# A change to a kernel

A Trainium2 kernel in raw Bass. Each change is traced through the code before it is run; then its result is given, and at the end why.

## The inputs

The reference program's inputs, by name, type and shape:

~~~text
L0_attn_a_x: float32 [2, 512, 256]
L0_attn_a_w_qkv: float32 [5120, 256]
L0_attn_a_w_o: float32 [256, 2048]
L0_attn_a_q_norm_w: float32 [128]
L0_attn_a_q_norm_b: float32 [128]
L0_attn_a_k_norm_w: float32 [128]
L0_attn_a_k_norm_b: float32 [128]
L0_attn_b_Wq: bfloat16 [256, 256]
L0_attn_b_bq: bfloat16 [256]
L0_attn_b_Wk: bfloat16 [256, 64]
L0_attn_b_bk: bfloat16 [64]
L0_attn_b_Wv: bfloat16 [256, 64]
L0_attn_b_bv: bfloat16 [64]
L0_attn_b_Wo: bfloat16 [256, 256]
L0_ffn_router_w: float32 [64, 256]
L0_ffn_router_bias: float32 [64]
L0_ffn_gate_w: float32 [64, 64, 256]
L0_ffn_up_w: float32 [64, 64, 256]
L0_ffn_down_w: float32 [64, 256, 64]
L0_ffn_sh_gate_w: float32 [2, 256, 256]
L0_ffn_sh_up_w: float32 [2, 256, 256]
L0_ffn_sh_down_w: float32 [2, 256, 256]
~~~

## The kernel

This version passes the check below. Parts that the changes do not touch are left out, as marked.

~~~python
from contextlib import ExitStack
import numpy as np
import concourse.bass as bass
from concourse import mybir
F32 = mybir.dt.float32
BF16 = mybir.dt.bfloat16
U32 = mybir.dt.uint32
ACT = mybir.ActivationFunctionType
ALU = mybir.AluOpType
AX = mybir.AxisListType.X
ds = bass.ds
P = 128
B, S, D = 2, 512, 256
N = B * S
NT = N // P
ST = S // P
KT = D // P
LN_EPS, HEAD_EPS = 1e-5, 1e-6
H, KV, HD = 16, 4, 128
REP = H // KV
QC, KC = REP * HD, HD
COLS = QC + 2 * KC
LAG = REP + 1
# ... lines 24 to 27 left out
BCOLS = QK + BKV * BD
SPLITS = 8
QUADS = B * BKV
# ... lines 31 to 39 left out
FT = SF // P
FAR = 4096.0
HUGE = 3e38
SCORE_AT = [2 * S - P, 2 * S, S, 0]
TURNED_AT = [0, S, 2 * S, 2 * S - P]
WIDE = 2 * S + 2 * P
IN_BANK = [[3], [2, 0], [1]]
NB = len(IN_BANK)
def program(nc, t, out):
    with ExitStack() as ctx:
        def sb(name, shape, dt=F32, stack=ctx):
            return stack.enter_context(nc.sbuf_tensor(name, shape, dt))
        def sem(name):
            return ctx.enter_context(nc.semaphore(name))
        ps = ctx.enter_context(nc.psum_tensor("ps", [P, 8, 512], F32))
        wide = ps[:, 4:7, :].rearrange("p a b -> p (a b)")
        x = sb("x_res", [P, NT, D])
        xn = sb("xn", [P, NT, D])
        xnT = sb("xnT", [P, KT, N])
        ident = sb("ident", [P, P])
        identb = sb("identb", [P, P], BF16)
        maskb = sb("maskb", [P, S], BF16)
        half = sb("half", [P, 8])
        ln_st = sb("ln_st", [P, NT, 6])
        ln_mv = sb("ln_mv", [P, NT, 2])
        ln_ve = sb("ln_ve", [P, NT])
        ln_rs = sb("ln_rs", [P, NT])
        in_a = ExitStack()
        sums = sb("sums", [P, 2, ST], F32, in_a)
        negmax = sb("negmax", [P, 2, ST], F32, in_a)
        rinv = sb("rinv", [P, ST], F32, in_a)
        wo = sb("w_o", [P, H, D], F32, in_a)
        oT = sb("oT", [P, H, B, S], F32, in_a)
        wq = sb("w_qkv_a", [P, 2, KT, COLS], F32, in_a)
        wg = sb("w_gate", [P, KT, QC], F32, in_a)
        cosf = sb("cosf", [P, ST, HD], F32, in_a)
        sinf = sb("sinf", [P, ST, HD], F32, in_a)
        nvec = sb("nvec", [P, 4, HD], F32, in_a)
        rotA = sb("rotA", [P, 2, ST, HD], F32, in_a)
        rotB = sb("rotB", [P, 2, ST, HD], F32, in_a)
        biasT = sb("biasT", [P, 2, S], F32, in_a)
        nq = sb("nq", [P, REP + 1, HD], F32, in_a)
        ma = sb("ma", [P, REP + 1, HD], F32, in_a)
        mb = sb("mb", [P, REP + 1, HD], F32, in_a)
        hst = sb("hst", [P, REP + 1, 6], F32, in_a)
        hmv = sb("hmv", [P, REP + 1, 2], F32, in_a)
        hve = sb("hve", [P, REP + 1], F32, in_a)
        hneg = sb("hneg", [P, REP + 1], F32, in_a)
        hgo = sb("hgo", [P, 1], F32, in_a)
        hrs = sb("hrs", [P, REP + 1], F32, in_a)
        hnm = sb("hnm", [P, REP + 1], F32, in_a)
# ... lines 91 to 97 stand in the diff
        low = ExitStack()
        lg = sb("lg", [P, NT, E], F32, low)
        lb = sb("lb", [P, NT, E], F32, low)
        ex = sb("ex", [P, NT, E], F32, low)
# ... lines 102 to 130 left out
        hup = xg[:].rearrange("p g d -> p (g d)").rearrange("p (c s) -> p c s", s=S)
        low.close()
        low = ExitStack()
        bqkv = sb("b_qkv_rows", [P, B, BKV * (BREP + 1), ST, BD], F32, low)
# ... lines 135 to 138 left out
        bqkT = sb("b_qkT", [P, 3, BREP + 1, S], BF16, low)
# ... lines 140 to 143 left out
        bo = sb("b_o", [P, 2, S], F32, low)
        low.close()
        boN = xnT[:].rearrange("p k n -> p (k n)").rearrange("p (b n c) -> p b n c", b=B, n=ST)
        boT = xn[:].rearrange("p n d -> p (n d)").rearrange("p (b k s) -> p b k s", b=B, k=KT)
# ... lines 148 to 151 left out
        bmxT = at_wd[:, RING * WIDE:RING * WIDE + S].bitcast(BF16).rearrange("p (a s) -> p a s", a=2)
# ... lines 153 to 172 left out
        y_dram = nc.dram_tensor("y_rows", [SLOTS, D], F32).ap()
        ld_x = [sem(f"ld_x{i}") for i in range(2)]
        ld_id = sem("ld_id")
        ld_mask = sem("ld_mask")
# ... lines 177 to 182 stand in the diff
        half_ready = sem("half_ready")
        ln_stats = sem("ln_stats")
        ln_aggr = sem("ln_aggr")
        ln_var = sem("ln_var")
        ln_rstd = sem("ln_rstd")
        xn_ready = sem("xn_ready")
        xn_turned = sem("xn_turned")
# ... lines 190 to 196 stand in the diff
        kv_mm = sem("kv_mm")
        gate_mm = sem("gate_mm")
        gate_done = sem("gate_done")
        v_done = sem("v_done")
# ... lines 201 to 208 left out
        qk_turned = sem("qk_turned")
        qkT_done = sem("qkT_done")
# ... lines 211 to 218 left out
        oT_done = sem("oT_done")
# ... lines 220 to 289 left out
        b_rinv = sem("b_rinv")
        b_bn = sem("b_bn")
        b_ot = sem("b_ot")
        b_oc = sem("b_oc")
# ... lines 294 to 299 stand in the diff
        SMALL_HEADS = QUADS * BREP
        OUT_STEPS = (29, 30, 31, 33)
        small = ps[:, 0:NB, :].rearrange("p a b -> p (a b)")
        heads20 = lambda v: v.rearrange("p (h d) -> p h d", d=BD)
        NQ = BREP * ST
        def parts_of(slot):
            v = stack[:, slot].rearrange("p h n c d -> p (h n) c d")
            return v[:, 0:NQ], v[:, NQ:]
        TURN_AT = (0, 4, 4, 4)
        EARLY = 6
        MARKED_BY = (0, 0, 0, 1, 3, NT)
        OUT_BANK = (0, 1, 3)
        def first_bank(r):
            return 4 if r < LAG and r % 2 == 1 else 0
        def group_of(r, i):
            return r // 8 if i is None else i + r // 8
        def over_tiles(v, swapped=False):
            v = v.rearrange("p (a b) -> p a b", a=2)
# ... lines 318 to 324 stand in the diff
        def _(sp):
            sp.dma_start(x[:, 0:ST, :], t["x"][0].rearrange("(n p) d -> p n d", p=P)).then_inc(ld_x[0], 16)
            sp.dma_start(ident[:], t["ident"]).then_inc(ld_id, 16)
            sp.dma_start(wq[:, 0], t["w_qkv"][0]).then_inc(ld_wq[0], 16)
            sp.dma_start(nvec[:], t["nvec"]).then_inc(ld_const, 16)
            sp.dma_start(cosf[:], t["cosf"]).then_inc(ld_const, 16)
            sp.dma_start(sinf[:], t["sinf"]).then_inc(ld_const, 16)
            sp.dma_start(x[:, ST:NT, :], t["x"][1].rearrange("(n p) d -> p n d", p=P)).then_inc(ld_x[1], 16)
            sp.dma_start(identb[:], t["identb"]).then_inc(ld_mask, 16)
            sp.dma_start(maskb[:], t["maskb"]).then_inc(ld_mask, 16)
            for g in range(KV):
                if g >= 2:
# ... lines 337 to 350 stand in the diff
                sp.dma_start(tile[:], t[name]).then_inc(ld_sh, 16)
            sp.dma_start(wgu[:], t["w_gateup"]).then_inc(ld_gu, 16)
            sp.wait_ge(wo_mm, NT)
            sp.dma_start(wd[:], t["w_down"]).then_inc(ld_dn, 16)
            for tile, name in ((bb, "b_bias"), (bcos, "b_cos"), (bsin, "b_sin"), (pick, "b_pick")):
                sp.dma_start(tile[:], t[name]).then_inc(ld_b, 16)
            def experts(l):
                sp.wait_ge(xn_ready, (2 * l + 2) * NT)
                if l > 0:
                    for g in range(GROUPS):
                        sp.wait_ge(xg_in[g], l * 16)
                sp.dma_start(xn_dram.rearrange("(n p) d -> p n d", p=P), xn[:]).then_inc(xn_out, 16)
                for g in range(GROUPS):
                    sp.wait_ge(yg_done, l * GROUPS + g + 1)
                    sp.dma_start(y_dram[g * P:(g + 1) * P, :], yg[:, g % 2]).then_inc(y_out[g % 2], 16)
            experts(0)
            sp.wait_ge(b_pv, QUADS)
            sp.dma_start(wd[:], t["w_down"]).then_inc(ld_dn, 16)
            experts(1)
            for n in range(0, NT, 2):
                sp.wait_ge(x_added, 3 * NT + n + 2)
                sp.dma_start(out.rearrange("b (n p) d -> p (b n) d", p=P)[:, n:n + 2], x[:, n:n + 2]).then_inc(stored, 16)
            sp.wait_ge(stored, NT // 2 * 16)
        @block.gpsimd
        def _(pool):
            pool.memset(half[:], -0.5).then_inc(half_ready, 1)
            pool.wait_ge(half_ready, 1)
            def ln_power(r, b):
# ... lines 379 to 386 stand in the diff
                    if r >= 1:
                        pool.wait_ge(norm_done, s * (REP + 1))
# ... lines 389 to 400 stand in the diff
                pool.memset(bv[:, :, :, BD:BD + 1], 1.0).then_inc(bv_zero, 1)
                pool.memset(bv[:, :, :, BD + 1:], 0.0).then_inc(bv_zero, 1)
                pool.memset(bz[:], 0.0).then_inc(bv_zero, 1)
                def by_cos(Q):
# ... lines 405 to 409 left out
                    pool.tensor_tensor(bt1[:, Q % 2].rearrange("p (h c) -> p h c", h=BREP + 1), rows.rearrange("p h n d -> p h (n d)"),
                                       bcos[:].unsqueeze(1).broadcast_to([P, BREP + 1, ST * BD]), ALU.mult).then_inc(b_t1, 1)
                    return rows
                def by_sin(Q, rows):
                    turned = lambda v: v.rearrange("p h n (u d) -> p (h n) u d", u=2)
                    pool.tensor_tensor(bt2[:, Q % 2].rearrange("p (h u d) -> p h u d", u=2, d=BD // 2), turned(rows)[:, :, ::-1],
                                       turned(bsin[:]), ALU.mult).then_inc(b_t2, 1)
                def rotated(Q):
                    pool.wait_ge(b_t1, Q + 1)
                    pool.wait_ge(b_t2, Q)
                    pool.tensor_tensor(bt1[:, Q % 2], bt1[:, Q % 2], bt2[:, Q % 2], ALU.add).then_inc(b_rot, 1)
# ... lines 421 to 434 left out
                def masked(u):
                    for c, at in enumerate((0, TURNED_AT[3])):
                        pool.wait_ge(b_exp, NB * u + 2 + c)
                        v = bP[:, u % RING, at:at + 2 * S] if c == 0 else bP[:, u % RING, at:at + 2 * P]
# ... lines 439 to 458 left out
            def experts(l):
                def hidden(c):
                    pool.wait_ge(sh_act, l * 8 + c + 1)
                    pool.wait_ge(sh_up, l * EARLY + c + 1)
                    at = hsh[:, c % FT, (c // FT) * S:(c // FT + 1) * S]
                    pool.tensor_tensor(at, at, hup[:, c], ALU.mult).then_inc(sh_h, 1)
                for b in range(B):
                    ln_power(2 * l + 1, b)
# ... lines 467 to 483 left out
                for n in range(NT):
# ... lines 485 to 491 left out
                    if l == 0 and n >= NT - 2:
                        ln_power(2, n - (NT - 2))
# ... lines 494 to 496 left out
        @block.scalar
        def _(act):
            def xnT_copies(r, some=range(NT // 2)):
                for c in some:
# ... lines 501 to 507 stand in the diff
                    if r >= 2:
                        act.wait_ge(rope_done, s - 1)
                    bank = first_bank(r - 1)
                    for h in range(REP + 1):
# ... lines 512 to 522 stand in the diff
                        act.wait_ge(p_turned, s - LAG)
                    for bank, tiles in enumerate(IN_BANK):
                        act.wait_ge(max_done, (s - LAG) * NB + bank + 1)
                        for i4 in tiles:
                            at = SCORE_AT[i4]
                            op = nc.scalar.activation(probs[:, at:at + (i4 + 1) * P], wide[:, at:at + (i4 + 1) * P],
                                                      ACT.Exp, bias=negmax[:, kp, i4:i4 + 1], scale=-1.0,
                                                      accum_out=sums[:, kp, i4:i4 + 1])
                        op.then_inc(exp_done, 1)
                if 1 <= r <= TILES:
                    act.wait_ge(kv_mm, s)
                    if r >= LAG + 1:
                        act.wait_ge(pv_mm, s - LAG)
                    nc.scalar.copy(vA[:, ((r - 1) // ST) % 2, (r - 1) % ST],
                                   ps[:, first_bank(r - 1) + 1, KC:2 * KC]).then_inc(v_done, 1)
                if r == 1:
# ... lines 539 to 544 stand in the diff
                        nc.scalar.copy(pT[:, a:b], wide[:, a:b]).then_inc(pT_done, 1)
            steps(act, step)
            def small_heads():
                def rows_out(c):
# ... lines 549 to 575 left out
                xnT_copies(2, (0, 1))
# ... lines 577 to 579 left out
                xnT_copies(2, (2, 3))
# ... lines 581 to 589 left out
                def exponentials(u):
                    if u >= RING:
                        act.wait_ge(b_pv, (u - RING) // BREP + 1)
                    for bank, (a, w) in enumerate(((0, S), (S, S), (2 * S, 2 * P))):
                        act.wait_ge(b_ks, NB * u + bank + 1)
                        nc.scalar.activation(bP[:, u % RING, a:a + w], wide[:, a:a + w], ACT.Exp, scale=SMALL_SCALE).then_inc(b_exp, 1)
# ... lines 596 to 603 left out
                for s in range(SMALL_HEADS + AGO):
# ... lines 605 to 607 left out
                    if h == 0 and Q >= 1 and Q <= QUADS:
# ... lines 609 to 611 left out
                        nc.scalar.copy(bmxT[:, (Q - 1) % 2], ps[:, 7, 0:S // 2].bitcast(BF16)).then_inc(b_mxT, 1)
# ... lines 613 to 621 left out
            def experts(l):
                xnT_copies(2 * l + 1)
                act.wait_ge(shifted, l + 1)
                nc.scalar.activation(ex[:], lg[:], ACT.Exp).then_inc(ex_done, 1)
                def hidden_act(c):
                    act.wait_ge(sh_mm, (l * 8 + c + 1) * 2 - 1)
                    nc.scalar.activation(hsh[:, c % FT, (c // FT) * S:(c // FT + 1) * S], ps[:, c % 2, :],
# ... lines 629 to 657 left out
        def _(dve):
            def masked_maximum(dst, scores, i4):
                return dve.tensor_tensor_reduce(out=scores, in0=scores, in1=maskb[:, S - (i4 + 1) * P:], scale=-1.0, scalar=HUGE,
                                                op0=ALU.add, op1=ALU.min, accum_out=dst)
            def ln_tile(r, n):
                if r > 0:
                    dve.wait_ge(x_added, (r - 1) * NT + n + 1)
                dve.bn_stats(ln_st[:, n], x[:, n]).then_inc(ln_stats, 1)
            def ln_moments(r, b):
                for n in range(b * ST, (b + 1) * ST):
                    dve.wait_ge(ln_stats, r * NT + n + 1)
                    dve.bn_aggr(ln_mv[:, n], ln_st[:, n]).then_inc(ln_aggr, 1)
                dve.wait_ge(ln_aggr, r * NT + (b + 1) * ST)
                at = slice(b * ST, (b + 1) * ST)
                dve.tensor_scalar(ln_ve[:, at], ln_mv[:, at, 1], LN_EPS, None, ALU.add).then_inc(ln_var, 1)
            def ln_apply(r, b):
                dve.wait_ge(ln_rstd, 2 * r + b + 1)
                for n in range(b * ST, (b + 1) * ST):
                    dve.tensor_scalar(xn[:, n], x[:, n], ln_mv[:, n, 0:1], ln_rs[:, n:n + 1], ALU.subtract,
                                      ALU.mult).then_inc(xn_ready, 1)
            def ln_behind(r, n):
                ln_tile(r, n)
                if n % ST == ST - 1:
# ... lines 681 to 705 stand in the diff
                dve.tensor_tensor(x[:, n], x[:, n], ps[:, OUT_BANK[n % len(OUT_BANK)], 0:D], ALU.add).then_inc(x_added, 1)
                ln_behind(1, n)
            def step(s, r, i=None):
                J = REP + 1
                def rotated():
# ... lines 711 to 716 left out
                    dve.tensor_tensor(plain(mb[:, 0:REP]), swapped(nq[:, 0:REP]),
                                      plain(rotB[:, 0, n:n + 1]).broadcast_to([P, REP, 2, HD // 2]), ALU.mult).then_inc(rotB_done, 1)
                    dve.tensor_tensor(plain(mb[:, REP:J]), swapped(nq[:, REP:J]), plain(rotB[:, 1, n:n + 1]),
                                      ALU.mult).then_inc(rotB_done, 1)
                    if r >= 2:
                        dve.wait_ge(rope_done, s - 1)
                    dve.tensor_tensor(ma[:, 0:REP], nq[:, 0:REP], rotA[:, 0, n:n + 1].broadcast_to([P, REP, HD]),
                                      ALU.mult).then_inc(rotA_done, 1)
                    dve.tensor_tensor(ma[:, REP], nq[:, REP], rotA[:, 1, n], ALU.mult).then_inc(rotA_done, 1)
                    dve.wait_ge(rotA_done, s * 2)
                    dve.wait_ge(rotB_done, s * 2)
                    dve.tensor_tensor(mb[:], ma[:], mb[:], ALU.add).then_inc(rope_done, 1)
                def query_moments():
# ... lines 730 to 732 left out
                    for h in range(REP):
                        dve.bn_stats(hst[:, h], ps[:, first_bank(r), h * HD:(h + 1) * HD]).then_inc(st_step, 1)
                def turned():
                    m = r - 1
                    st, n = (m // ST) % 2, m % ST
                    if r == 1:
                        dve.wait_ge(tab_ready, 2)
                    dve.wait_ge(qk_turned, s)
                    dve.tensor_tensor(kT[:, st, n * P:(n + 1) * P], ps[:, 2, 0:P], biasT[:, 1, n * P:(n + 1) * P],
                                      ALU.add).then_inc(qkT_done, 1)
                    dve.tensor_tensor(qT[:, st, :, n * P:(n + 1) * P], ps[:, 3, :].rearrange("p (h q) -> p h q", h=REP),
                                      biasT[:, 0:1, n * P:(n + 1) * P].broadcast_to([P, REP, P]), ALU.add).then_inc(qkT_done, 1)
                def key_moments():
                    dve.wait_ge(kv_mm, s + 1)
                    dve.bn_stats(hst[:, REP], ps[:, first_bank(r) + 1, 0:HD]).then_inc(st_step, 1)
# ... lines 748 to 752 left out
                    if 1 <= r < LAG:
                        dve.wait_ge(head_rs, s)
                    dve.tensor_scalar(hve[:], hmv[:, :, 1], HEAD_EPS, None, ALU.add).then_inc(st_done, 1)
                    dve.tensor_scalar(hneg[:], hmv[:, :, 0], -1.0, None, ALU.mult).then_inc(st_done, 1)
# ... lines 757 to 764 stand in the diff
                if LAG <= r < LAST - 1:
                    kp = (r - LAG) % 2
                    for bank, tiles in enumerate(IN_BANK):
                        dve.wait_ge(s_mm, (s - LAG) * NB + bank + 1)
                        for i4 in tiles:
                            at = SCORE_AT[i4]
                            op = masked_maximum(negmax[:, kp, i4:i4 + 1], wide[:, at:at + (i4 + 1) * P], i4)
                        op.then_inc(max_done, 1)
                if LAG <= r <= TILES:
                    rotated()
                if LAG <= r < LAST - 1:
# ... lines 776 to 780 left out
                    for i4 in range(ST):
                        at = SCORE_AT[i4]
                        dve.tensor_scalar(probs[:, at:at + (i4 + 1) * P], probs[:, at:at + (i4 + 1) * P],
                                          rinv[:, i4:i4 + 1], 0.5, ALU.mult, ALU.mult).then_inc(p_normed, 1)
                if r >= LAG + 1:
# ... lines 786 to 795 stand in the diff
                if LAG <= r <= TILES:
                    turned()
                if LAG <= r < TILES:
                    query_moments()
                if LAG <= r < TILES:
# ... lines 801 to 804 left out
            def small_heads():
# ... lines 806 to 808 left out
                dve.tensor_tensor(bt2[:, 0].rearrange("p (h u d) -> p h u d", u=2, d=BD // 2), turned(bqkv[:, 0, 0:BREP + 1])[:, :, ::-1],
                                  turned(bsin[:]), ALU.mult).then_inc(first_t2, 1)
                dve.wait_ge(b_t1, 1)
                dve.wait_ge(first_t2, 1)
                dve.tensor_tensor(bt1[:, 0], bt1[:, 0], bt2[:, 0], ALU.add).then_inc(first_rot, 1)
# ... lines 814 to 825 left out
                def maxima(s):
# ... lines 827 to 829 left out
                    for bank, tiles in enumerate(IN_BANK):
                        dve.wait_ge(b_s, NB * s + bank + 1)
                        for i4 in tiles:
                            at = SCORE_AT[i4]
                            op = masked_maximum(bneg[:, Q % 2, i4, h:h + 1], small[:, at:at + (i4 + 1) * P], i4)
# ... lines 835 to 851 left out
                def turned_out(Q, unit, bank):
# ... lines 853 to 856 left out
                    dve.tensor_copy(bqkT[:, Q % 3, a:b].rearrange("p h s -> p (h s)"),
                                    ps[:, bank, :].bitcast(BF16)[:, 0:(b - a) * S]).then_inc(b_qkT, 1)
                def normed(Q):
# ... lines 860 to 866 left out
                    dve.tensor_tensor(boN[:, b, :, g * BREP * BD:(g + 1) * BREP * BD].rearrange("p n (h d) -> p n h d", d=BD),
                                      rows[:, :, 0:BD].rearrange("p (n h) d -> p n h d", n=ST),
                                      brinv[:].rearrange("p (n h) -> p n h", n=ST).unsqueeze(3).broadcast_to([P, ST, BREP, BD]),
                                      ALU.mult).then_inc(b_bn, 1)
                def add_small(b, c, bank):
                    dve.wait_ge(b_wo, b * 2 + c + 1)
                    at = b * ST + 2 * c
                    dve.tensor_tensor(x[:, at:at + 2], x[:, at:at + 2], ps[:, bank, :].rearrange("p (n d) -> p n d", n=2),
                                      ALU.add).then_inc(x_added, 2)
                    for n in range(at, at + 2):
                        ln_tile(3, n)
# ... lines 878 to 891 left out
                ln_moments(3, 0)
# ... lines 893 to 895 left out
                ln_moments(3, 1)
                dve.wait_ge(b_wo, 2 * B)
                for b in range(B):
                    ln_apply(3, b)
            def experts(l):
# ... lines 901 to 913 left out
                link(dve.tensor_tensor(lb[:], bank, rbias[:].unsqueeze(1).broadcast_to([P, NT, E]), ALU.add))
# ... lines 915 to 927 left out
                link(dve.tensor_tensor(prod[:, 0:2], hot[:, 0:2], hot[:, 2:4], ALU.add))
                linked()
                dve.tensor_tensor(chosen[:], prod[:, 0], prod[:, 1], ALU.add).then_inc(chosen_done, 1)
                dve.wait_ge(ex_done, l + 1)
                link(dve.tensor_reduce(rz[:, 0], ex[:], AX, ALU.add))
# ... lines 933 to 935 left out
                link(dve.tensor_tensor(ex[:], ex[:], over_e(rz[:, 1]), ALU.mult))
# ... lines 937 to 939 left out
                dve.scalar_tensor_tensor(out=count[:], in0=chosen[:], scalar=-FAR, in1=ahead, op0=ALU.mult,
                                         op1=ALU.add).then_inc(counted, 1)
# ... lines 942 to 951 left out
                dve.scalar_tensor_tensor(out=token_of[:], in0=found[:, :, 0], scalar=float(P), in1=found_row[:],
                                         op0=ALU.mult, op1=ALU.add).then_inc(tokens_ready, 1)
                for it in range(1, GROUPS + 3):
                    if it <= GROUPS:
# ... lines 956 to 959 left out
                        for c in range(2):
                            dve.scalar_tensor_tensor(out=hg[:, g % 2, c], in0=gact[:, g % 2], scalar=parity[:, c:c + 1],
                                                     in1=ps[:, 2 + g % 2, F:2 * F], op0=ALU.mult, op1=ALU.mult).then_inc(hg_done, 1)
# ... lines 963 to 969 left out
                    if it <= 4 * TOPK:
                        linked()
                        if piece == 0:
                            link(dve.tensor_tensor(prod[:, j], hot[:, j], ex[:], ALU.mult))
                        elif piece == 1:
                            link(dve.tensor_reduce(score[:, j], prod[:, j], AX, ALU.add))
                        elif piece == 2:
                            link(dve.tensor_tensor(prod[:, j], hot[:, j], ahead, ALU.mult))
                        else:
                            link(dve.tensor_reduce(place[:, j], prod[:, j], AX, ALU.add))
                    elif it == 4 * TOPK + 1:
# ... lines 981 to 983 left out
                        link(dve.tensor_reduce(rz[:, 0], score[:].rearrange("p j n -> p n j"), AX, ALU.add))
                        linked()
                        dve.scalar_tensor_tensor(out=slot_of[:], in0=expert[:], scalar=float(CAP), in1=slot[:],
                                                 op0=ALU.mult, op1=ALU.add).then_inc(slots_ready, 1)
                        link(dve.reciprocal(rz[:, 1], rz[:, 0]))
                        link(dve.tensor_tensor(score[:], score[:], kept[:], ALU.mult))
                        linked()
                        link(dve.tensor_tensor(share[:], score[:], rz[:, 1].unsqueeze(1).broadcast_to([P, TOPK, NT]), ALU.mult))
                linked()
                assert done == (l + 1) * ROUTE, done
                for n in range(NT):
                    dve.wait_ge(sd_mm, l * NT + n + 1)
                    dve.tensor_tensor(x[:, n], x[:, n], ps[:, 4 + n % 4, 0:D], ALU.add).then_inc(sd_add, 1)
                    dve.wait_ge(rows_in[n % 2], (l * NT // 2 + n // 2 + 1) * TOPK * 16)
                    dve.wait_ge(sd_add, l * NT + n + 1)
                    for j in range(TOPK):
                        if j > 0:
                            dve.wait_ge(mixed, (l * NT + n) * (TOPK - 1) + j)
                        dve.scalar_tensor_tensor(out=x[:, n], in0=gath[:, n % 2, j], scalar=share[:, j, n:n + 1],
                                                 in1=x[:, n], op0=ALU.mult, op1=ALU.add) \
                            .then_inc(mixed if j < TOPK - 1 else x_added, 1)
                    if EARLY + n < 8:
# ... lines 1006 to 1008 left out
                        at = hsh[:, c % FT, (c // FT) * S:(c // FT + 1) * S]
                        dve.tensor_tensor(at, at, ps[:, 2 + c % 2, :], ALU.mult).then_inc(sh_late, 1)
# ... lines 1011 to 1015 left out
        @block.tensor
        def _(pe):
            def turn_xn(r, b):
                for n in range(b * ST, (b + 1) * ST):
                    pe.wait_ge(xn_ready, r * NT + n + 1)
                    for k in range(KT):
                        at = (n % 2 * KT + k) * P
                        mm = pe.transpose(ps[:, TURN_AT[r] + n // 2, at:at + P], xn[:, n, k * P:(k + 1) * P], ident[:])
                    mm.then_inc(xn_turned, 1)
            pe.wait_ge(ld_id, 16)
            turn_xn(0, 0)
            pe.wait_ge(xnT_ready, ST // 2)
            def turn_tables():
                pe.wait_ge(tab_step, 2)
                for c in range(2):
                    for n in range(ST):
                        mm = pe.transpose(ps[:, 6 + c, n * P:(n + 1) * P], bias_part[c][0][:, n], ident[:])
                    mm.then_inc(tab_turned, 1)
            def project(dst, s, r, i, a, b):
                st, n = (r // ST) % 2, r % ST
                col = st * S + n * P
                for k in range(KT):
                    if i is None:
                        w = wq[:, (r // 8) % 2, k, a:b]
                    else:
                        w = wq[:, ds((i + r // 8) % 2, 1), k, a:b].rearrange("p a b -> p (a b)")
                    mm = pe.matmul(dst, xnT[:, k, col:col + P], w, start=(k == 0), stop=(k == KT - 1))
                return mm
            def project_out(n):
                if n == 0:
                    pe.wait_ge(ld_wo, 16)
                    pe.wait_ge(oT_done, HEADS - REP)
                if n == ST:
                    pe.wait_ge(oT_done, HEADS)
                if n >= len(OUT_BANK):
                    pe.wait_ge(x_added, n - len(OUT_BANK) + 1)
                for h in range(H):
# ... lines 1053 to 1058 stand in the diff
                    project_out(ST - 1)
                if LAG <= r < LAST - 1:
                    k = r - LAG
                    st, h = (k // REP) % 2, k % REP
                    if h == 0:
# ... lines 1064 to 1069 stand in the diff
                        for i4 in tiles:
                            at = SCORE_AT[i4]
                            mm = pe.matmul(wide[:, at:at + (i4 + 1) * P], qT[:, st, h, i4 * P:(i4 + 1) * P],
                                           kT[:, st, 0:(i4 + 1) * P], start=True, stop=True)
                        mm.then_inc(s_mm, 1)
                if r >= LAG + 1:
                    st = ((r - LAG - 1) // REP) % 2
                    pe.wait_ge(pT_done, (s - LAG) * 3)
                    if r > TILES:
                        pe.wait_ge(v_done, TILES)
                    if r >= LAG + 2:
                        pe.wait_ge(oT_done, s - LAG - 1)
                    for j in range(ST):
                        mm = pe.matmul(ps[:, 7, j * P:S], vA[:, st, j], pT[:, TURNED_AT[j]:TURNED_AT[j] + S - j * P],
                                       start=(j == 0), stop=(j == ST - 1))
                    mm.then_inc(pv_mm, 1)
                if LAST - ST <= r < LAST - 1:
                    project_out(r - (LAST - ST))
                def turn_last():
# ... lines 1089 to 1096 stand in the diff
                def project_queries(s, r):
                    if r % 8 == 0:
                        g = group_of(r, i)
                        if i is None:
# ... lines 1101 to 1109 left out
                def project_keys(s, r):
                    if r >= LAG:
                        pe.wait_ge(v_done, s)
                    elif r >= 2:
                        pe.wait_ge(v_done, s - 1)
                    project(ps[:, first_bank(r) + 1, 0:2 * KC], s, r, i, QC, QC + 2 * KC).then_inc(kv_mm, 1)
                if r < LAG:
# ... lines 1117 to 1128 stand in the diff
                    if r < TILES:
                        project_queries(s, r)
                    if r <= TILES:
                        turn_last()
                    if r < TILES:
                        project_keys(s, r)
                if LAG <= r < LAST - 1:
                    pe.wait_ge(p_normed, (s - LAG + 1) * ST)
                    for i4 in range(ST):
                        for j in range(i4 + 1):
                            src = SCORE_AT[i4] + j * P
# ... lines 1140 to 1158 stand in the diff
            for b in range(B):
                turn_xn(1, b)
            def small_heads():
                def project_small(b):
                    for n in range(b * ST, (b + 1) * ST):
                        pe.matmul(ps[:, n, 0:BCOLS], ones[:], bb[:], start=True, stop=False)
                        for k in range(KT):
                            mm = pe.matmul(ps[:, n, 0:BCOLS], xnT[:, k, n * P:(n + 1) * P], wb[:, k],
                                           start=False, stop=(k == KT - 1))
                        mm.then_inc(b_mm, 1)
                def turn_unit(Q, unit, bank):
# ... lines 1170 to 1174 left out
                    for c, h in enumerate(((BREP,), (0, 1), (2, 3))[unit]):
# ... lines 1176 to 1179 left out
                turn_xn(2, 0)
                pe.wait_ge(xnT_ready, 2 * NT // 2 + ST // 2)
# ... lines 1182 to 1184 left out
                turn_xn(2, 1)
                pe.wait_ge(xnT_ready, 3 * NT // 2)
# ... lines 1187 to 1191 left out
                def query_scores(s, bank):
# ... lines 1193 to 1199 left out
                    for i4 in IN_BANK[bank]:
                        at = SCORE_AT[i4]
                        mm = pe.matmul(small[:, at:at + (i4 + 1) * P], bqkT[:, Q % 3, h, i4 * P:(i4 + 1) * P],
                                       bqkT[:, Q % 3, BREP, 0:(i4 + 1) * P], start=True, stop=True)
                    mm.then_inc(b_s, 1)
                def key_scores(u, bank):
# ... lines 1206 to 1213 left out
                    for j in ((0,), (1, 3), (2,))[bank]:
                        to = wide[:, TURNED_AT[j]:TURNED_AT[j] + S - j * P]
                        pe.matmul(to, bqkT[:, U % 3, BREP, j * P:(j + 1) * P], bqkT[:, U % 3, h, j * P:S], start=True, stop=False)
                        mm = pe.matmul(to, pick[:, h], bmxT[:, U % 2, j * P:S], start=False, stop=True)
# ... lines 1218 to 1228 left out
                def values(Q):
# ... lines 1230 to 1233 left out
                    for j in range(ST):
                        for h in range(BREP):
                            mm = pe.matmul(ps[h * 32:(h + 1) * 32, 3, j * P:S], bv[:, b * ST + j, g],
                                           bP[:, (Q * BREP + h) % RING, TURNED_AT[j]:TURNED_AT[j] + S - j * P],
                                           start=(j == 0), stop=(j == ST - 1))
                    mm.then_inc(b_pv, 1)
                def heads_turned(Q):
                    pe.wait_ge(b_ov, Q + 1)
                    for n in range(ST):
                        mm = pe.transpose(ps[:, 3, n * P:(n + 1) * P], bo[:, Q % 2, n * P:(n + 1) * P], ident[:])
                    mm.then_inc(b_nt, 1)
                def result_turned(b, k, bank):
                    pe.wait_ge(b_bn, BKV * (b + 1))
                    for n in range(ST):
                        mm = pe.transpose(ps[:, bank, n * P:(n + 1) * P], boN[:, b, n, k * P:(k + 1) * P], ident[:])
# ... lines 1249 to 1297 left out
            def experts(l):
                if l > 0:
                    for b in range(B):
                        turn_xn(3, b)
                pe.wait_ge(xnT_ready, (2 * l + 2) * NT // 2)
                if l == 0:
                    pe.wait_ge(ld_sh, 12 * 16)
                for n in range(NT):
                    for k in range(KT):
                        mm = pe.matmul(ps[:, 4, n * E:(n + 1) * E], xnT[:, k, n * P:(n + 1) * P], wr[:, k],
                                       start=(k == 0), stop=(k == KT - 1))
                mm.then_inc(r_mm, 1)
                def hidden_mm(c):
                    for bank, w in ((c % 2, wsg), (2 + c % 2, wsu)):
                        for k in range(KT):
                            mm = pe.matmul(ps[:, bank, :], w[:, k, (c % FT) * P:(c % FT + 1) * P],
                                           xnT[:, k, (c // FT) * S:(c // FT + 1) * S], start=(k == 0), stop=(k == KT - 1))
# ... lines 1315 to 1341 left out
                for it in range(GROUPS + 3):
# ... lines 1343 to 1358 left out
                    if 2 <= it <= GROUPS + 1:
# ... lines 1360 to 1363 left out
                        pe.transpose(ps[:, 4, 0:P], hg[:, g % 2].rearrange("p c f -> p (c f)"), ident[:]).then_inc(hg_turned, 1)
# ... lines 1365 to 1418 left out
        "cosf": by_tile(np.concatenate([c, c], 1)),
        "sinf": by_tile(np.concatenate([-s, s], 1)),
    }
def laid_out(i):
# ... lines 1423 to 1425 left out
    gate = w[H * HD:2 * H * HD].reshape(KV, QC, D)
# ... lines 1427 to 1436 left out
    bias = np.zeros((P, BCOLS), bw[3].dtype)
    bias[0] = np.concatenate([grouped(bw[3], bw[4]), bw[5]])
# ... lines 1439 to 1465 left out
~~~

## The check

Each version is built for the chip and then run in the instruction-level simulator with its race detector on. The run must end, and the outputs must be finite and agree with the reference within bounds. A version can fail by a data race, a semaphore race, a deadlock, NaN or inf, wrong values, a read of memory that it has not written, or a refusal by the build. The simulator fills memory that was never written with NaN and refuses most reads of bytes that still belong to an earlier tile.

## Change 1, to the kernel above

~~~diff
--- before.py
+++ after.py
@@ -91,7 +91,8 @@
         qT = sb("qT", [P, 2, REP, S], F32, in_a)
         kT = sb("kT", [P, 2, S], F32, in_a)
         vA = sb("vA", [P, 2, ST, HD], F32, in_a)
-        gate = sb("gate", [P, 2, S], F32, in_a)
+        qbias = sb("qbias", [P, 2, S], F32, in_a)
+        lnm = sb("lnm", [P, 2, ST], F32, in_a)
         pT = sb("pT", [P, WIDE], F32, in_a)
         probs = sb("probs", [P, WIDE], F32, in_a)
         in_a.close()
@@ -177,6 +178,8 @@
         ld_const = sem("ld_const")
         scaled = sem("scaled")
         bias_step = sem("bias_step")
+        ln_negated = sem("ln_negated")
+        ln_shift = sem("ln_shift")
         ld_wq = [sem(f"ld_wq{i}") for i in range(2)]
         ld_wg = sem("ld_wg")
         ld_wo = sem("ld_wo")
@@ -190,7 +193,6 @@
         xnT_ready = sem("xnT_ready")
         tab_step = sem("tab_step")
         tab_made = sem("tab_made")
-        key_step = sem("key_step")
         tab_turned = sem("tab_turned")
         tab_ready = sem("tab_ready")
         q_mm = sem("q_mm")
@@ -294,6 +296,14 @@
         b_wo = sem("b_wo")
         TILES, HEADS = 2 * KV * ST, 2 * KV * REP
         LAST = HEADS + LAG + 1
+        AHEAD = 2 * REP
+        GATES_AT = ((0, 1), (), (2, 3), (4, 5), (6, 7))
+        def gate_bank(k):
+            if k >= AHEAD:
+                return 2
+            return 2 + k if k < 2 else 6 + k % 2
+        def gated(k):
+            return oT[:, (k // (2 * REP)) * REP + k % REP, (k // REP) % 2]
         def steps(eng, body):
             for s in range(LAST):
                 body(s, s)
@@ -318,7 +328,7 @@
             v = v[:, ::-1, :] if swapped else v
             return v.unsqueeze(1).broadcast_to([P, ST, 2, HD // 2])
         halves = lambda a: a.rearrange("p n (a b) -> p n a b", a=2)
-        bias_part = [[v.rearrange("p (n d) -> p n d", d=HD) for v in (gate[:, 0], gate[:, 1])],
+        bias_part = [[v.rearrange("p (n d) -> p n d", d=HD) for v in (qbias[:, 0], qbias[:, 1])],
                      [v.rearrange("p (n d) -> p n d", d=HD) for v in (probs[:, 0:S], pT[:, 0:S])]]
         block = ctx.enter_context(nc.Block())
         @block.sync
@@ -337,14 +347,11 @@
                     sp.wait_ge(kv_mm, 8 * (g - 1))
                 if g > 0:
                     sp.dma_start(wq[:, g % 2], t["w_qkv"][g]).then_inc(ld_wq[g % 2], 16)
-                if g >= 2:
-                    sp.wait_ge(gate_mm, 8 * (g - 1))
-                if g != 1:
-                    sp.dma_start(wg[:], t["w_gate"][max(g - 1, 0)]).then_inc(ld_wg, 16)
+                if g >= 1:
+                    sp.wait_ge(gate_mm, AHEAD * g)
+                sp.dma_start(wg[:], t["w_gate"][g]).then_inc(ld_wg, 16)
                 if g == 1:
                     sp.dma_start(wo[:], t["w_o"]).then_inc(ld_wo, 16)
-            sp.wait_ge(gate_mm, 8 * (KV - 1))
-            sp.dma_start(wg[:], t["w_gate"][KV - 1]).then_inc(ld_wg, 16)
             sp.wait_ge(oT_done, HEADS)
             for tile, name in ((wsg, "w_sgate"), (wsu, "w_sup"), (wsd, "w_sdown"), (wr, "w_router"),
                                (rbias, "rbias"), (iota, "iota"), (near, "near"), (number, "number"), (nought, "nought"), (parity, "parity"), (tri, "tri"), (ones, "ones")):
@@ -379,8 +386,12 @@
                 pool.wait_ge(ln_var, 2 * r + b + 1)
                 at = slice(b * ST, (b + 1) * ST)
                 pool.tensor_tensor(ln_rs[:, at], ln_ve[:, at], half[:, at], ALU.pow).then_inc(ln_rstd, 1)
-            for b in range(B):
-                ln_power(0, b)
+            def bias_table(c):
+                for i, half_table in enumerate((cosf, sinf)):
+                    pool.tensor_tensor(halves(bias_part[c][i]), halves(half_table[:]), over_tiles(nvec[:, 2 * c + 1], i == 1), ALU.mult).then_inc(bias_step, 1)
+                pool.wait_ge(bias_step, 2 * c + 2)
+                pool.tensor_tensor(bias_part[c][0], bias_part[c][0], bias_part[c][1], ALU.add).then_inc(tab_step, 1)
+            ln_power(0, 0)
             def step(s, r, i=None):
                 if r < TILES:
                     pool.wait_ge(st_done, 2 * (s + 1))
@@ -389,12 +400,14 @@
                     pool.tensor_tensor(hrs[:], hve[:], half[:, 0:REP + 1], ALU.pow).then_inc(head_pow, 1)
                     pool.wait_ge(head_pow, s + 1)
                     pool.tensor_tensor(hnm[:], hneg[:], hrs[:], ALU.mult).then_inc(head_rs, 1)
+                if r == 0:
+                    ln_power(0, 1)
+                    pool.wait_ge(ln_rstd, 2)
+                    pool.wait_ge(ln_negated, 1)
+                    pool.tensor_tensor(lnm[:, 1], lnm[:, 0], ln_rs[:, ST:], ALU.mult).then_inc(ln_shift, 1)
+                    bias_table(1)
             pool.wait_ge(scaled, 1)
-            for c, (half_table, v) in enumerate(((cosf, nvec[:, 1]), (sinf, nvec[:, 1]))):
-                pool.tensor_tensor(halves(bias_part[0][c]), halves(half_table[:]), over_tiles(v, c == 1), ALU.mult).then_inc(bias_step, 1)
-            pool.wait_ge(bias_step, 2)
-            pool.tensor_tensor(bias_part[0][0], bias_part[0][0], bias_part[0][1], ALU.add).then_inc(tab_step, 1)
-            pool.wait_ge(tab_made, 4)
+            bias_table(0)
             steps(pool, step)
             def small_heads():
                 pool.wait_ge(x_added, 2 * NT)
@@ -501,7 +514,10 @@
                     act.wait_ge(xn_turned, r * NT + 2 * c + 2)
                     nc.scalar.copy(xnT[:, :, c * 2 * P:(c + 1) * 2 * P].rearrange("p k (n q) -> p n k q", n=2),
                                    ps[:, TURN_AT[r] + c, :].rearrange("p (n k q) -> p n k q", n=2, k=KT)).then_inc(xnT_ready, 1)
-            xnT_copies(0)
+            xnT_copies(0, (0, 1))
+            def gate_out(k):
+                act.wait_ge(gate_mm, k + 1)
+                nc.scalar.activation(gated(k), ps[:, gate_bank(k), :], ACT.Tanh, scale=0.5).then_inc(gate_done, 1)
             def step(s, r, i=None):
                 if 1 <= r <= TILES:
                     act.wait_ge(head_rs, s)
@@ -512,11 +528,11 @@
                         src = ps[:, bank, h * HD:(h + 1) * HD] if h < REP else ps[:, bank + 1, 0:HD]
                         nc.scalar.activation(nq[:, h], src, ACT.Identity, bias=hnm[:, h:h + 1],
                                              scale=hrs[:, h:h + 1]).then_inc(norm_done, 1)
-                if r >= LAG + 1:
-                    act.wait_ge(gate_mm, s - LAG)
-                    if r >= LAG + 3:
-                        act.wait_ge(oT_done, s - LAG - 2)
-                    nc.scalar.activation(gate[:, (r - LAG - 1) % 2], ps[:, 2, :], ACT.Tanh, scale=0.5).then_inc(gate_done, 1)
+                if r >= LAG + 1 and r - LAG - 1 + AHEAD < HEADS:
+                    gate_out(r - LAG - 1 + AHEAD)
+                if r == 1:
+                    for k in GATES_AT[0]:
+                        gate_out(k)
                 if LAG <= r < LAST - 1:
                     kp = (r - LAG) % 2
                     if r >= LAG + 1:
@@ -539,6 +555,14 @@
                     for c in range(2):
                         act.wait_ge(tab_turned, c + 1)
                         nc.scalar.copy(biasT[:, c], ps[:, 6 + c, :]).then_inc(tab_ready, 1)
+                    act.wait_ge(ln_shift, 1)
+                    for n in range(ST, NT):
+                        nc.scalar.activation(xn[:, n], x[:, n], ACT.Identity, bias=lnm[:, 1, n - ST:n - ST + 1],
+                                             scale=ln_rs[:, n:n + 1]).then_inc(xn_ready, 1)
+                    xnT_copies(0, (2, 3))
+                if 1 < r < LAG:
+                    for k in GATES_AT[r]:
+                        gate_out(k)
                 if LAG <= r < LAST - 1:
                     act.wait_ge(p_turned, s - LAG + 1)
                     for a, b in ((0, S), (S, 2 * S), (2 * S, WIDE)):
@@ -681,25 +705,23 @@
                     ln_moments(r, n // ST)
                 if n == NT - 2 or n == NT - 1:
                     ln_apply(r, n - (NT - 2))
-            for b in range(B):
-                dve.wait_ge(ld_x[b], 16)
-                for n in range(b * ST, (b + 1) * ST):
-                    ln_tile(0, n)
-                ln_moments(0, b)
-                if b == 0:
-                    ln_apply(0, 0)
-                    dve.wait_ge(ld_const, 3 * 16)
-                    dve.tensor_scalar(nvec[:, 0:2], nvec[:, 0:2], HD ** -0.5, None, ALU.mult).then_inc(scaled, 1)
-            ln_apply(0, 1)
+            dve.wait_ge(ld_x[0], 16)
+            for n in range(ST):
+                ln_tile(0, n)
+            ln_moments(0, 0)
+            ln_apply(0, 0)
+            dve.wait_ge(ld_const, 3 * 16)
+            dve.tensor_scalar(nvec[:, 0:2], nvec[:, 0:2], HD ** -0.5, None, ALU.mult).then_inc(scaled, 1)
             dve.wait_ge(scaled, 1)
             for c in range(2):
                 dve.tensor_tensor(halves(rotA[:, c]), halves(cosf[:]), over_tiles(nvec[:, 2 * c]), ALU.mult).then_inc(tab_made, 1)
                 dve.tensor_tensor(halves(rotB[:, c]), halves(sinf[:]), over_tiles(nvec[:, 2 * c], True), ALU.mult).then_inc(tab_made, 1)
-            def key_bias():
-                for c, table in enumerate((cosf, sinf)):
-                    dve.tensor_tensor(halves(bias_part[1][c]), halves(table[:]), over_tiles(nvec[:, 3], c == 1), ALU.mult).then_inc(key_step, 1)
-                dve.wait_ge(key_step, 2)
-                dve.tensor_tensor(bias_part[1][0], bias_part[1][0], bias_part[1][1], ALU.add).then_inc(tab_step, 1)
+            def second_half():
+                dve.wait_ge(ld_x[1], 16)
+                for n in range(ST, NT):
+                    ln_tile(0, n)
+                ln_moments(0, 1)
+                dve.tensor_scalar(lnm[:, 0], ln_mv[:, ST:, 0], -1.0, None, ALU.mult).then_inc(ln_negated, 1)
                 dve.wait_ge(tab_made, 4)
             def add_output(n):
                 dve.wait_ge(wo_mm, n + 1)
@@ -757,8 +779,8 @@
                 if r < LAG:
                     query_moments()
                     key_moments()
-                    if r == 1:
-                        key_bias()
+                    if r == 0:
+                        second_half()
                     if r >= 1:
                         rotated()
                         turned()
@@ -786,10 +808,7 @@
                     k = r - LAG - 1
                     dve.wait_ge(pv_mm, s - LAG)
                     dve.wait_ge(gate_done, s - LAG)
-                    g, h = group_of(k, i), k % REP
-                    dst = oT[:, g * REP + h, (k // REP) % 2] if i is None else \
-                        oT[:, ds(g * REP + h, 1), (k // REP) % 2].rearrange("p a b -> p (a b)")
-                    dve.scalar_tensor_tensor(out=dst, in0=gate[:, k % 2], scalar=1.0, in1=ps[:, 7, :], op0=ALU.add,
+                    dve.scalar_tensor_tensor(out=gated(k), in0=gated(k), scalar=1.0, in1=ps[:, 7, :], op0=ALU.add,
                                              op1=ALU.mult).then_inc(oT_done, 1)
                 if r >= LAST - ST + 1:
                     add_output(r - (LAST - ST + 1))
@@ -1053,6 +1072,16 @@
                     mm = pe.matmul(ps[:, OUT_BANK[n % len(OUT_BANK)], 0:D], oT[:, h, n // ST, (n % ST) * P:(n % ST + 1) * P],
                                    wo[:, h], start=(h == 0), stop=(h == H - 1))
                 mm.then_inc(wo_mm, 1)
+            def project_gate(k):
+                if k % AHEAD == 0:
+                    pe.wait_ge(ld_wg, 16 * (k // AHEAD + 1))
+                if k % REP == 0 and k == REP:
+                    pe.wait_ge(xnT_ready, NT // 2)
+                st, h = (k // REP) % 2, k % REP
+                for c in range(KT):
+                    mm = pe.matmul(ps[:, gate_bank(k), :], wg[:, c, h * HD:(h + 1) * HD], xnT[:, c, st * S:(st + 1) * S],
+                                   start=(c == 0), stop=(c == KT - 1))
+                mm.then_inc(gate_mm, 1)
             def step(s, r, i=None):
                 J = REP + 1
                 if r == LAST - 1:
@@ -1064,6 +1093,7 @@
                         pe.wait_ge(qkT_done, 2 * (s - 1))
                     if r == LAG:
                         pe.wait_ge(v_done, s - 1)
+                        pe.wait_ge(gate_done, AHEAD)
                     for bank, tiles in enumerate(IN_BANK):
                         if r >= LAG + 1:
                             pe.wait_ge(pT_done, (s - LAG - 1) * 3 + bank + 1)
@@ -1089,8 +1119,10 @@
                     pe.wait_ge(rope_done, s)
                     if r >= 2:
                         pe.wait_ge(qkT_done, 2 * s - 2)
+                    if r == 1:
+                        pe.wait_ge(gate_done, len(GATES_AT[0]))
                     if r >= LAG + 1:
-                        pe.wait_ge(gate_done, s - LAG)
+                        pe.wait_ge(gate_done, min(s - LAG + AHEAD, HEADS))
                     for h in range(REP):
                         pe.transpose(ps[:, 3, h * P:(h + 1) * P], mb[:, h], ident[:])
                     pe.transpose(ps[:, 2, 0:P], mb[:, REP], ident[:]).then_inc(qk_turned, 1)
@@ -1117,12 +1149,16 @@
                     for tile in (0, 1) if r == 0 else (r + 1,) if r + 1 < LAG else ():
                         project_queries(tile, tile)
                         project_keys(tile, tile)
-                    if r == 0:
-                        turn_xn(0, 1)
                     if r == 1:
                         turn_tables()
+                        turn_xn(0, 1)
                         pe.wait_ge(ld_mask, 2 * 16)
-                        pe.wait_ge(xnT_ready, NT // 2)
+                    for k in GATES_AT[r]:
+                        if r == 2:
+                            pe.wait_ge(tab_ready, 2)
+                        if k >= 4:
+                            pe.wait_ge(gate_done, k - 1)
+                        project_gate(k)
                     if r >= 1:
                         turn_last()
                 else:
@@ -1140,19 +1176,13 @@
                             at = TURNED_AT[j] + (i4 - j) * P
                             mm = pe.transpose(wide[:, at:at + P], probs[:, src:src + P], ident[:])
                     mm.then_inc(p_turned, 1)
-                    k = r - LAG
-                    st, h = (k // REP) % 2, k % REP
-                    if k % 8 == 0:
-                        g = group_of(k, i)
-                        pe.wait_ge(ld_wg, 16 * (g + 1))
-                    if r <= TILES:
-                        pe.wait_ge(qkT_done, 2 * s - 1)
-                    if r >= LAG + 1:
-                        pe.wait_ge(gate_done, s - LAG)
-                    for c in range(KT):
-                        mm = pe.matmul(ps[:, 2, :], wg[:, c, h * HD:(h + 1) * HD], xnT[:, c, st * S:(st + 1) * S],
-                                       start=(c == 0), stop=(c == KT - 1))
-                    mm.then_inc(gate_mm, 1)
+                    k = r - LAG + AHEAD
+                    if k < HEADS:
+                        if r <= TILES:
+                            pe.wait_ge(qkT_done, 2 * s - 1)
+                        if r >= LAG + 1:
+                            pe.wait_ge(gate_done, k)
+                        project_gate(k)
             steps(pe, step)
             for n in range(ST, NT):
                 project_out(n)
~~~

### Trace

1. The diff, hunk by hunk.
   - SBUF: `gate` (4 KiB per partition) becomes `qbias` (4 KiB), plus `lnm` (32 B).
   - Semaphores: `ln_negated` and `ln_shift` are added, `key_step` is removed.
   - Helpers: `AHEAD = 8`, `GATES_AT`, `gate_bank` and `gated` (a slice of `oT`). `bias_part[0]` moves to `qbias`.
   - SP: `wg` loads are re-timed on `gate_mm`.
   - Pool: `bias_table(c)`, and `ln_power(0, 1)` plus `ln_shift` inside step 0. The `tab_made` wait goes.
   - ACT: only copies (0, 1) of `xnT` come before the steps. `gate_out` is added. Step 1 normalises `xn` tiles 4 to 7 and runs copies (2, 3).
   - DVE: `second_half` at r = 0, and the output product is done in place in `oT`.
   - PE: `project_gate`, new `gate_done` waits, and `turn_xn(0, 1)` moved from r = 0 to r = 1. `pe.wait_ge(xnT_ready, NT // 2)` leaves r = 1.

2. Space. In the printed allocations the persistent part is 26,720 B. The `in_a` part is about 163,700 B, of which `oT` is 65,536 and `qT` and `wo` are 16,384 each. The total is near 186 KiB, and the growth is 32 B. The Trainium skill's SBUF page gives about 208 KiB usable, so no pressure appears.

3. Gate indices. `gated(k)` has head row (k//8)*4 + k%4 and batch (k//4)%2.
   - k = 0 gives (0, 0), k = 4 gives (0, batch 1), k = 8 gives (4, 0), k = 31 gives (15, 1).
   - All 32 slots are distinct, and each is written by ACT before DVE's in-place product.
   - DVE at r waits `gate_done >= s - LAG`, which is k + 1 for k = r - 6. The operand is covered, and only `ps[:, 7, :]` comes from PSUM.

4. Can the `wg` loads hang or mix increments? Load 0 issues at once. Load g waits `gate_mm >= 8g`.
   - Gates 0 to 7 are projected at r = 0, 2, 3, 4, and gate 8 at r = 5 waits `ld_wg >= 32`.
   - Gate 15 falls at r = 12, gate 23 at r = 20, gate 31 at r = 28.
   - Each load waits for the previous group's matmuls, which followed that group's `ld_wg` wait. Two loads are never in flight together on this semaphore.
   - `wq` for group 2 needs `gate_mm` 8 (r = 4) and is used at tile 16. That closes without a cycle.

5. Steady state of bank 2. At r the PE projects gate r + 3 after `qkT_done >= 2s - 1`, so the key transpose has been read. The next `turn_last` waits `min(s + 3, 32)`, exactly the earlier gate plus one.
   - At r = 6 that is 9, for gate 8. At r = 29 it is 32, for gate 31.
   - ACT's last `gate_out(31)` is at r = 29, before the work that PE needs later. Both the count and the order hold.

6. Banks 6 and 7 in the first steps. Tables go there at r = 1, and gates 2 and 3 at r = 2 wait `tab_ready >= 2`.
   - Gate 4 waits `gate_done` 3, gate 5 waits 4, gate 6 waits 5, gate 7 waits 6. Each one's bank was read by then.
   - At r = 5 `pe.wait_ge(gate_done, AHEAD)` precedes the scores in banks 4 to 6. This closes.

7. New normalisation of tiles 4 to 7. DVE waits `ld_x[1]`, makes the statistics and `lnm[:, 0]`, and increments `ln_negated`. Pool waits `ln_rstd >= 2` and `ln_negated`, writes `lnm[:, 1]`, and increments `ln_shift`. ACT waits `ln_shift`, then computes x*rs - mean*rs.
   - The values match the old form. `bias_table(1)` waits `bias_step >= 4` before its sum, and `tab_step` reaches 2.
   - `xn_ready` 1 to 4 come from DVE. ACT's increments come after it saw `xn_turned` 4, so no wait can be met by the wrong engine.

8. Banks 2 and 3 in the first steps. At r = 0 PE puts gate 0 in bank 2 and gate 1 in bank 3. At r = 1, `turn_xn(0, 1)` writes `TURN_AT[0] + n // 2`, so tiles 4 and 5 go to bank 2 and tiles 6 and 7 to bank 3.
   - Is gate 0 still being read then? The PE waits `xn_ready >= 5`, which ACT increments after `gate_out(0)` and `gate_out(1)` in its own queue. The Trainium skill's TensorE page calls that queue strict FIFO. The gates are out.

9. What holds banks 2 and 3 until the transposed `xn` is copied? The reader is ACT at r = 1, `xnT_copies(0, (2, 3))`: it waits `xn_turned` 6 and copies bank 2, waits 8 and copies bank 3, bringing `xnT_ready` to 3 and 4.
   - PE at r = 1 runs `turn_tables()`, `turn_xn(0, 1)`, `pe.wait_ge(ld_mask, 2 * 16)`, an empty loop since `GATES_AT[1] = ()`, then `turn_last()`.
   - `turn_last` writes `ps[:, 3, h * P:(h + 1) * P]` for four heads and `ps[:, 2, 0:P]`, the same two banks.

10. Does a wait in `turn_last` cover that? At r = 1 it has `rope_done >= 1` and `gate_done >= 2`.
    - `gate_done` 2 comes from `gate_out(1)`, ahead of the copies in ACT's order.
    - `rope_done` 1 comes from DVE's `rotated` at step 1, on `nq` rows that ACT normalised at the head of step 1, also ahead of the copies. A few lines at the start of `rotated` are left out. They are unchanged, and the printed lines of that function name nothing produced after the copies.
    - `ld_mask` concerns only DMA.
    - The former `pe.wait_ge(xnT_ready, NT // 2)` stood just before this `turn_last`. It now exists only in `project_gate(4)` at r = 3, too late.

11. Timing of the pair. Once tile 7's transposes are issued, the PE goes straight on to the query transposes into bank 3. ACT can start copying bank 3 only after `xn_turned` reaches 8, and must copy bank 2 too. The write and the read are unordered and close in time, and they share bank and partitions. The Trainium skill's PSUM page says such an engine pair collides and must be guarded by semaphore per bank and quadrant. If the write lands first, `xnT` for batch 1 also takes query data.

12. Reads of `xnT` for batch 1. Tile 4 is projected at r = 3 before gate 4's wait. However `turn_last` at r = 2 waits `rope_done` 2, which follows ACT's step 2 normalisation and therefore its step 1 copies. That read is ordered. The same chain starts one step too late for step 10.

13. Weighing. No cycle, space fault or unwritten read appeared. The gate relocation and weight loads close. The one fault lies at PE step 1: `turn_last` writes PSUM banks 3 and 2 while ACT's copies of tiles 4 to 7 from those banks have nothing ordering them first. It is present on every schedule, early in the run, ahead of any comparison of values. The forecast is a data race.

Verdict before the run: it fails with a data race (chance of passing: 5 in 100).

### Result

The version failed with a data race.

~~~text
PsumBankConflict: PSUM bank conflict (core 0): PE WRITE(ps) and the earlier Activation READ(ps) both use PSUM bank 2, partitions 0-31, and nothing orders them: the earlier instruction is Activation instruction #17 and engine PE is only synchronized with Activation instructions through #16.
Prior Instruction I-999 : ACT TensorCopy wait:S[xn_turned]>=6 out=[dt.float32@xnT_set+512:[[2048, 128], [128, 2], [1024, 2], [1, 128]]] in=[dt.float32@ps_set+1024:[[4096, 128], [1, 512]]]  update:S[xnT_ready]++1
Current Instruction I-5264 :  PE Matmult out=[dt.float32@ps_set+1024:[[4096, 128], [1, 128]]] in=[dt.float32@ident_set:[[128, 128], [1, 128]], dt.float32@mb_set+512:[[640, 128], [1, 128]]] start_tensor_calc=True stop_tensor_calc=True is_transpose=True tile_size=(128, 128) tile_position=(0, 0)  update:S[qk_turned]++1
~~~

## Trying a fix

Steps 9 and 10 found this. The ACT copy waiting `xn_turned` 6 reads bank 2 (`xnT_copies`, c = 2); the PE key transpose from `mb` offset 512, incrementing `qk_turned`, overwrites it. The removed `xnT_ready` wait of `NT // 2` must return before `turn_last`, after `turn_xn(0, 1)`.

~~~diff
--- before.py
+++ after.py
@@ -1154,4 +1154,5 @@
                         turn_xn(0, 1)
                         pe.wait_ge(ld_mask, 2 * 16)
+                        pe.wait_ge(xnT_ready, NT // 2)
                     for k in GATES_AT[r]:
                         if r == 2:
~~~

`xnT_ready` reaches 4 only after ACT has copied banks 2 and 3, so both transposes of `turn_last` follow those reads. The wait stands after `turn_tables` and all of `turn_xn(0, 1)`, which ACT needs first, and ACT needs no `qk_turned` before the copies, so no cycle appears. Space and counts do not change. The remaining risk is a second fault among the moved gates or left-out lines; the printed bank, load and table waits close. Chance of passing: 90 in 100.

The patched version passed the check.

The pass confirms that the wait orders both copies before `turn_last`; it shows nothing for a chip, where the patched version was not run. The patch cures the fault and keeps the change. "must return" is too strong: any other wait before `turn_last` that follows both copies would also do, if it closes no cycle. "both transposes" is false: `turn_last` issues five, into two banks. The later wait in `project_gate(4)` is now redundant.

## Why change 1 failed

The deciding rule, from the message and the Trainium skill's PSUM page, is that two engines on one bank and quadrant need an ordering, reads against writes included. Before the change, `pe.wait_ge(xnT_ready, NT // 2)` just ahead of `turn_last` gave it. By that page a chip could be harmed: if the two accesses overlap in time, the collision raises an error and readers mostly get wrong data. Not run on a chip.

The trace in hindsight. The forecast of a data race was right, and steps 9 and 10 decided it. Step 11 mentions only "query data"; that fits bank 3, while the pair in the message is the key transpose into bank 2. Step 10 leaned on left-out lines at the start of `rotated`; the message bears it out, since PE was synchronised only through #16. Step 12's chain also passes through those lines, and the pass does not test it, because the restored wait now orders that read directly. The bank 3 overlap is a second case of the same fault, not named in the message, and the same wait closes it. The patched version's pass agrees with the closings in steps 4 to 7.

To carry over. When a wait on the read that empties a PSUM bank is removed, or that read is moved later in its engine's queue, find the next write to that bank from an engine other than the reader's and check that the waits before it cover that read itself, directly or through other engines, not just earlier instructions on the reader's queue.
